# A change to a kernel

A Trainium2 kernel in raw Bass. Each change is traced through the code before it is run; then its result is given, and at the end why.

## The inputs

The reference program's inputs, by name, type and shape:

~~~text
x: float32 [4, 256, 256]
ctx_512: float32 [4, 256, 64]
g_xattn: float32 [1]
g_ffn: float32 [1]
L0_xattn_W0: float32 [8, 64, 32]
L0_xattn_a_self0: float32 [8, 32]
L0_xattn_a_neigh0: float32 [8, 32]
L0_xattn_b0: float32 [8, 32]
L0_xattn_W1: float32 [8, 256, 32]
L0_xattn_a_self1: float32 [8, 32]
L0_xattn_a_neigh1: float32 [8, 32]
L0_xattn_b1: float32 [8, 32]
L0_ffn_Wg1: float32 [8, 256]
L0_ffn_Wg2: float32 [8, 8]
L0_ffn_Wup: float32 [8, 128, 256]
L0_ffn_bup: float32 [8, 128]
L0_ffn_Wdown: float32 [8, 256, 128]
L0_ffn_bdown: float32 [8, 256]
~~~

## The kernel

This version passes the check below. Parts that the changes do not touch are left out, as marked.

~~~python
from contextlib import ExitStack
import numpy as np
import concourse.bass as bass
from concourse import mybir
ALU = mybir.AluOpType
ACT = mybir.ActivationFunctionType
AX = mybir.AxisListType
F32 = mybir.dt.float32
F32R = mybir.dt.float32r
BF16 = mybir.dt.bfloat16
I32 = mybir.dt.int32
U32 = mybir.dt.uint32
P = 128
B, N, D = 4, 256, 256
FIN = 64
H, FO = 8, 32
E, HE = 8, 128
T = B * N
NT = T // P
C = N // P
STEPS = B * E
PICK_LAG = 8
DOWN_LAG = PICK_LAG + 3
SILU_SLOTS = PICK_LAG + 2
HID_SLOTS = 4
WQ = 4
EQ = E // WQ
WARM_UP = 16
EPS = 1e-5
MASK = 1e10
LRELU = 0.2
PK_W0, PK_B0, PK_GATE, PK_BUP, PK_WG1, PK_WG2 = 0, 256, 258, 260, 268, 284
PK = PK_WG2 + E * E
def build(nc, x, ctx_in, ctx_t, small, w1, bias_2, b0_r, b1_r, wup, wdown, bdown_2, check_w, avec, out):
    with ExitStack() as stack:
        def sb(name, shape, dt=F32):
            return stack.enter_context(nc.sbuf_tensor(name, shape, dt))
        def sem(name):
            return stack.enter_context(nc.semaphore(name))
        x_sb = sb("x_sb", [P, NT, D])
        ctx_sb = sb("ctx_sb", [P, NT, FIN])
        small_sb = sb("small_sb", [P, PK])
# ... lines 43 to 47 left out
        gates = sb("gates", [P, 2])
# ... lines 49 to 58 left out
        wdown_hi, wdown_lo = sb("wdown_hi", [P, E, D], F32R), sb("wdown_lo", [P, E, D], F32R)
# ... lines 60 to 70 left out
        top = sb("top", [P, NT, 8])
        onehot = sb("onehot", [P, NT, N], BF16)
# ... lines 73 to 115 left out
        hid_hi, hid_lo = sb("hid_hi", [P, HID_SLOTS, N], F32R), sb("hid_lo", [P, HID_SLOTS, N], F32R)
        out_sb = sb("out_sb", [P, NT, D])
        pick_f = out_sb[0:2 * E, 0:E * P // D, :].rearrange("k a (b n) -> k (a b) n", n=P)
        def slots(t):
            flat = t.rearrange("p b c n -> p (b c n)") if len(t.shape) == 4 else t.rearrange("p a b -> p (a b)")
            return [flat[:, k * C * N:(k + 1) * C * N].rearrange("p (c n) -> p c n", c=C) for k in range(4)]
# ... lines 122 to 137 left out
        bank = stack.enter_context(nc.psum_tensor("bank", [P, 8, 512], F32))
        TURN, ONCE, TWICE, FEAT0, FEAT1 = (2, 0, 2, 0), 4, 5, (6, 7, 6, 7), (1, 3, 6, 7)
        XT, ROUTE, UP, PICK, DOWN = 0, 2, (4, 5), (1, 3), (6, 7)
# ... lines 141 to 143 left out
        raw_zero, ident_bf_rdy, ident_rdy, pick_raw, pick_rdy, consts_rdy, ones_r_rdy, gates_rdy, bias_zero = (
            sem(n) for n in ("raw_zero", "ident_bf_rdy", "ident_rdy", "pick_raw", "pick_rdy", "consts_rdy", "ones_r_rdy",
                             "gates_rdy", "bias_zero"))
        ctx_hi_rdy, ctx_lo_rdy, w0_hi_rdy, w0_lo_rdy, w1_hi_rdy, w1_lo_rdy, wup_hi_rdy, wup_lo_rdy = (
            sem(n) for n in ("ctx_hi_rdy", "ctx_lo_rdy", "w0_hi_rdy", "w0_lo_rdy", "w1_hi_rdy", "w1_lo_rdy", "wup_hi_rdy",
                             "wup_lo_rdy"))
        wdown_hi_rdy, wdown_lo_rdy, bdown_hi_rdy, bdown_lo_rdy, wg1_hi_rdy, wg1_lo_rdy, bias_hi_rdy, bias_rdy = (
            sem(n) for n in ("wdown_hi_rdy", "wdown_lo_rdy", "bdown_hi_rdy", "bdown_lo_rdy", "wg1_hi_rdy", "wg1_lo_rdy",
                             "bias_hi_rdy", "bias_rdy"))
        top_rdy, onehot_rdy, turn_mm, onehot_t_rdy, once_mm, once_rdy, twice_mm, twice_rdy = (
            sem(n) for n in ("top_rdy", "onehot_rdy", "turn_mm", "onehot_t_rdy", "once_mm", "once_rdy", "twice_mm",
                             "twice_rdy"))
        feat0_mm, neg0_rdy, exp0_rdy, h1_rdy, h1_hi_rdy, h1_lo_rdy = (
            sem(n) for n in ("feat0_mm", "neg0_rdy", "exp0_rdy", "h1_rdy", "h1_hi_rdy", "h1_lo_rdy"))
        feat1_mm, neg1_rdy, exp1_rdy, elu1_rdy, xa_rdy = (
            sem(n) for n in ("feat1_mm", "neg1_rdy", "exp1_rdy", "elu1_rdy", "xa_rdy"))
        peaks_part, peaks_rdy, peaks_all_rdy, check_step, xsq_rdy, flag_step, good_rdy, flag_rdy = (
# ... lines 161 to 167 left out
        up_mm, pick_mm, silu_rdy, hid_rdy, hid_hi_rdy, hid_lo_rdy, down_mm, out_rdy, stored = (
            sem(n) for n in ("up_mm", "pick_mm", "silu_rdy", "hid_rdy", "hid_hi_rdy", "hid_lo_rdy", "down_mm", "out_rdy",
                             "stored"))
# ... lines 171 to 177 left out
        VEC_HEAD = 5
        VEC_LAYER = 4 + H * VEC_HEAD
        VEC_GRAPH = 6 + 2 * VEC_LAYER
        LOGIT_STEPS = 2 + C
        SCORE_STEPS = 9
        def pair(b):
            return slice(C * b, C * b + C)
        def act_out(n):
            k = n % SILU_SLOTS
            return elu_exp[:, k // C, k % C, :] if k < B * C else act_more[:, k - B * C, :]
        def turned_bank(b):
            return bank[:, TURN[b], 0:N].bitcast(BF16).rearrange("p (c n) -> p c n", c=C)
        def both(k):
            return bank[:, k, :].rearrange("p (c n) -> p c n", c=C)
        def quarter(q):
            return slice(q * EQ * HE, (q + 1) * EQ * HE), slice(q * EQ, (q + 1) * EQ)
        def on_general(eng, body):
            eng.wait_ge(flag_rdy, 1)
            v = eng.value_load(flag[0:1, 0:1])
            with eng.If(v != 0):
                body()
            with eng.Else():
                eng.wait_ge(flag_rdy, 1)
            eng.wait_ge(flag_rdy, 1)
        @block.sync
        def _(sp):
            def load_x(b):
                sp.dma_start(x_sb[:, pair(b), :], x[b].rearrange("(c p) d -> p c d", p=P)).then_inc(x_in[b], 16)
            load_x(0)
            load_x(1)
            sp.dma_start(small_sb[:], small).then_inc(small_ld, 16)
            sp.wait_ge(bias_zero, 1)
            sp.dma_start(bias_sb[0:33:32, :, :], bias_2).then_inc(bias_ld, 16)
            load_x(2)
            load_x(3)
            sp.dma_start(w1_sb[:], w1).then_inc(w1_ld, 16)
            sp.dma_start(wup_sb[:], wup).then_inc(wup_ld, 16)
            sp.dma_start(wdown_sb[:], wdown).then_inc(wdown_ld, 16)
            sp.dma_start(bdown_sb[:], bdown_2).then_inc(bdown_ld, 16)
            sp.dma_start(check_sb[:], check_w).then_inc(check_ld, 16)
            sp.dma_start(a_sb[:], avec.rearrange("k h o -> h k o")).then_inc(check_ld, 16)
            def store(run):
                for b in range(B):
                    sp.wait_ge(out_rdy, NT * run + C * (b + 1))
                    sp.dma_start(out[b].rearrange("(c p) d -> p c d", p=P), out_sb[:, pair(b), :]).then_inc(stored, 16)
                sp.wait_ge(stored, 16 * B * (run + 1))
            store(0)
            def general():
                sp.dma_start(b_bc[:, 0, :], b0_r.broadcast_to([P, H * FO])).then_inc(g_bc_ld, 16)
                sp.dma_start(b_bc[:, 1, :], b1_r.broadcast_to([P, H * FO])).then_inc(g_bc_ld, 16)
                for k in range(4):
                    sp.dma_start(a_bc[k][:, 0, :], avec[k].rearrange("h o -> (h o)").rearrange("(a n) -> a n", a=1)
                                 .broadcast_to([P, H * FO])).then_inc(g_bc_ld, 16)
                with sp.Fori(0, B) as b:
                    sp.wait_ge(g_xa, b + 1)
                    sp.dma_start(ctxt_b, ctx_t[:, bass.ds(b * N, N)]).then_inc(g_graph_ld, 16)
                store(1)
            on_general(sp, general)
        def row_power(pool, run, b):
            nb = run * B + b
            pool.wait_ge(mv_rdy, (nb + 1) * C)
            nc.gpsimd.tensor_scalar(veps[:, pair(b)], mv[:, pair(b), 1], EPS, None, ALU.add).then_inc(veps_rdy, 1)
            pool.wait_ge(veps_rdy, nb + 1)
            nc.gpsimd.tensor_tensor(rstd[:, pair(b)], veps[:, pair(b)], powers[:, 0:C], ALU.pow).then_inc(rstd_rdy, 1)
        def scores(pool, run, b):
            nb = run * B + b
            r = pair(b)
            done = [nb * SCORE_STEPS]
            def link(ins, chained=True):
                done[0] += 1
                ins.then_inc(score_step, 1)
                if chained:
                    pool.wait_ge(score_step, done[0])
            pool.wait_ge(lidx_rdy, C * (nb + 1))
            link(nc.gpsimd.tensor_copy(lidx_f[:, r, 0:2], lidx[:, r, 0:2]))
            pool.wait_ge(lth_rdy, nb + 1)
            link(nc.gpsimd.tensor_scalar(prob[:, 0, r], lth[:, r], 0.5, 0.5, ALU.mult, ALU.add), False)
            link(nc.gpsimd.tensor_scalar(prob[:, 1, r], lth[:, r], -0.5, 0.5, ALU.mult, ALU.add))
            for k in range(2):
                for t in range(C * b, C * b + C):
                    link(nc.gpsimd.tensor_scalar(hit[:, k, t, :], expert_no[:], lidx_f[:, t, k:k + 1], prob[:, k, t:t + 1],
                                                 ALU.is_equal, ALU.mult), k == 1 and t == C * b + C - 1)
            link(nc.gpsimd.tensor_tensor(score[:, r, :], hit[:, 0, r, :], hit[:, 1, r, :], ALU.add))
            link(nc.gpsimd.tensor_copy(score_hi[:, r, :], score[:, r, :]))
            if run >= 1:
                pool.wait_ge(score_mm, run * B)
            nc.gpsimd.tensor_copy(score_parts[:, r, 0:E], score_hi[:, r, :].bitcast(F32)).then_inc(score_rdy, 1)
            nc.gpsimd.tensor_tensor(score_parts[:, r, E:2 * E], score[:, r, :], score_hi[:, r, :].bitcast(F32),
                                    ALU.subtract).then_inc(score_rdy, 1)
            assert done[0] == (nb + 1) * SCORE_STEPS
        @block.gpsimd
        def _(pool):
            nc.gpsimd.memset(ident_bf[:], 0.0).then_inc(raw_zero, 1)
            nc.gpsimd.memset(pick_f, 0.0).then_inc(raw_zero, 1)
            nc.gpsimd.memset(ident[:], 0.0).then_inc(raw_zero, 1)
            pool.wait_ge(raw_zero, 1)
            nc.gpsimd.affine_select(out=ident_bf[:], in_=ident_bf[:], compare_op=ALU.not_equal, fill=1.0, base=0,
# ... lines 275 to 283 left out
            nc.gpsimd.iota(expert_no[:], pattern=[[1, E]], base=0, channel_multiplier=0,
                           allow_small_or_imprecise_dtypes=True).then_inc(consts_rdy, 1)
            nc.gpsimd.memset(ones[:], 1.0).then_inc(consts_rdy, 1)
            nc.gpsimd.memset(powers[:, 0:NT], -0.5).then_inc(consts_rdy, 1)
            nc.gpsimd.memset(powers[:, NT:2 * NT], 0.5).then_inc(consts_rdy, 1)
            pool.wait_ge(consts_rdy, 4)
            for t in range(C * (B - 1), NT):
                pool.wait_ge(top_rdy, t + 1)
                nc.gpsimd.tensor_scalar(onehot[:, t, :], x_sb[:, t, :], top[:, t, 0:1], None, ALU.is_equal).then_inc(onehot_rdy, 1)
            pool.wait_ge(w1_hi_rdy, 1)
            nc.gpsimd.tensor_tensor(w1_lo[:], w1_sb[:], w1_hi[:].bitcast(F32), ALU.subtract).then_inc(w1_lo_rdy, 1)
            def wup_part(q):
                cols, _ = quarter(q)
                pool.wait_ge(wup_hi_rdy, q + 1)
                nc.gpsimd.tensor_tensor(wup_lo[:, :, cols], wup_sb[:, :, cols], wup_hi[:, :, cols].bitcast(F32),
                                        ALU.subtract).then_inc(wup_lo_rdy, 1)
            def wdown_part(q):
                _, es = quarter(q)
                pool.wait_ge(wdown_hi_rdy, q + 1)
                nc.gpsimd.tensor_tensor(wdown_lo[:, es, :], wdown_sb[:, es, :], wdown_hi[:, es, :].bitcast(F32),
                                        ALU.subtract).then_inc(wdown_lo_rdy, 1)
            wup_part(0)
            row_power(pool, 0, 0)
            wup_part(1)
            wup_part(2)
            row_power(pool, 0, 1)
            wup_part(3)
            scores(pool, 0, 0)
            row_power(pool, 0, 2)
            wdown_part(0)
            row_power(pool, 0, 3)
            for q in range(1, WQ):
                wdown_part(q)
            scores(pool, 0, 1)
            done = [0]
            def link(ins):
                done[0] += 1
                ins.then_inc(check_step, 1)
                pool.wait_ge(check_step, done[0])
            def tt(o, a, b, op):
                link(nc.gpsimd.tensor_tensor(o, a, b, op))
            def ts(o, a, *rest):
                link(nc.gpsimd.tensor_scalar(o, a, *rest))
            def check_bound():
                pool.wait_ge(peaks_rdy, 1)
                nc.gpsimd.partition_all_reduce(peaks_all[:], peaks[:], P, bass.bass_isa.ReduceOp.max).then_inc(peaks_all_rdy, 1)
                pool.wait_ge(peaks_all_rdy, 1)
                cmax, c0, c1, as0, an0, as1, an1, b0max = (peaks_all[:, k:k + 1] for k in range(8))
# ... lines 332 to 361 left out
            def general():
                for b in range(B):
                    row_power(pool, 1, b)
                for b in range(B):
                    scores(pool, 1, b)
            on_general(pool, general)
        def act_xt(act, run, b):
            act.wait_ge(xt_mm, run * B + b + 1)
            nc.scalar.copy(xt_hi[:, b, :, :], both(XT)).then_inc(xt_hi_rdy, 1)
        def act_gate(act, run, b):
            act.wait_ge(gate_in_rdy, run * B + b + 1)
            nc.scalar.activation(gate_h[:, pair(b), :], gate_in[:, pair(b), :], ACT.Tanh).then_inc(gate_h_rdy, 1)
        def act_diff(act, run, b):
            act.wait_ge(ldiff_rdy, run * B + b + 1)
            nc.scalar.activation(lth[:, pair(b)], ldiff[:, pair(b)], ACT.Tanh, scale=0.5).then_inc(lth_rdy, 1)
        def act_silu(act, run, k):
            n = run * STEPS + k
            act.wait_ge(up_mm, n + 1)
            if n >= SILU_SLOTS:
                act.wait_ge(hid_rdy, n - SILU_SLOTS + 1)
            elif n % C == 0 and n < B * C:
                act.wait_ge(xa_rdy, n // C + 1)
            nc.scalar.activation(act_out(n), bank[:, UP[n % 2], 0:N], ACT.Silu,
                                 bias=bup_sb[:, k % E:k % E + 1]).then_inc(silu_rdy, 1)
        def act_hid(act, run, k):
            n = run * STEPS + k
            act.wait_ge(hid_rdy, n + 1)
            if n >= HID_SLOTS:
                act.wait_ge(down_mm, n - HID_SLOTS + 1)
            nc.scalar.copy(hid_hi[:, n % HID_SLOTS, :], hid[:, n % 2, :]).then_inc(hid_hi_rdy, 1)
        def act_experts(act, run, extra):
            for i in range(STEPS + PICK_LAG):
                b, e = i // E, i % E
                if i < STEPS:
                    act_silu(act, run, i)
                    if b >= 1 and e == 2:
                        act_gate(act, run, b)
                    if e == (3 if b >= 1 else 1):
                        act_diff(act, run, b)
                for step in extra.get(i, ()):
                    step()
                if i >= PICK_LAG:
                    act_hid(act, run, i - PICK_LAG)
                if e == 4 and b + 1 < B:
                    act_xt(act, run, b + 1)
                if run == 0 and 12 <= i < 12 + NT:
                    t = i - 12
                    nc.scalar.activation(out_sq(t), x_sb[:, t, :], ACT.Square, accum_out=xsq[:, t:t + 1]).then_inc(xsq_rdy, 1)
        def out_sq(t):
            return h1[:, t // 2, t % 2, :]
        @block.scalar
        def _(act):
# ... lines 414 to 417 left out
            def turned(b):
                act.wait_ge(turn_mm, b + 1)
                nc.scalar.copy(onehot_t[:, b, :, :], turned_bank(b)).then_inc(onehot_t_rdy, 1)
            def once_copy(b):
                act.wait_ge(once_mm, b + 1)
                nc.scalar.copy(once[:, b, :, :], bank[:, ONCE, 0:N].rearrange("p (c n) -> p c n", c=C)).then_inc(once_rdy, 1)
            def twice_copy(b):
                act.wait_ge(twice_mm, b + 1)
                nc.scalar.copy(twice[:, b, :], bank[:, TWICE, 0:N]).then_inc(twice_rdy, 1)
            def minus0(b):
                act.wait_ge(feat0_mm, b + 1)
                nc.scalar.activation(elu_exp[:, b, :, :], both(FEAT0[b]), ACT.Relu, scale=-1.0).then_inc(neg0_rdy, 1)
            def exp0(b):
                act.wait_ge(neg0_rdy, b + 1)
                nc.scalar.activation(elu_exp[:, b, :, :], elu_exp[:, b, :, :], ACT.Exp, scale=-1.0).then_inc(exp0_rdy, 1)
            def h1_part(b):
                act.wait_ge(h1_rdy, b + 1)
                nc.scalar.copy(h1_hi[:, b, :, :], h1[:, b, :, :]).then_inc(h1_hi_rdy, 1)
            def minus1(b):
                act.wait_ge(feat1_mm, b + 1)
                nc.scalar.activation(elu_exp[:, b, :, :], both(FEAT1[b]), ACT.Relu, scale=-1.0).then_inc(neg1_rdy, 1)
            def exp1(b):
                act.wait_ge(neg1_rdy, b + 1)
                nc.scalar.activation(elu_exp[:, b, :, :], elu_exp[:, b, :, :], ACT.Exp, scale=-1.0).then_inc(exp1_rdy, 1)
            def wup_part(q):
                cols, _ = quarter(q)
                act.wait_ge(wup_ld, 16)
                nc.scalar.copy(wup_hi[:, :, cols], wup_sb[:, :, cols]).then_inc(wup_hi_rdy, 1)
            def wdown_part(q):
                _, es = quarter(q)
                act.wait_ge(wdown_ld, 16)
                nc.scalar.copy(wdown_hi[:, es, :], wdown_sb[:, es, :]).then_inc(wdown_hi_rdy, 1)
            turned(0)
            act.wait_ge(small_ld, 16)
            nc.scalar.copy(w0_hi[:], w0_sb).then_inc(w0_hi_rdy, 1)
            once_copy(0)
            act.wait_ge(bias_ld, 16)
            nc.scalar.copy(bias_parts[:], bias_sb[:]).then_inc(bias_hi_rdy, 1)
            turned(1)
            twice_copy(0)
            once_copy(1)
            turned(2)
            act.wait_ge(w1_ld, 16)
            nc.scalar.copy(w1_hi[:], w1_sb[:]).then_inc(w1_hi_rdy, 1)
            nc.scalar.activation(gates[:], small_sb[:, PK_GATE:PK_BUP], ACT.Tanh).then_inc(gates_rdy, 1)
            minus0(0)
            exp0(0)
            twice_copy(1)
            once_copy(2)
            turned(3)
            h1_part(0)
            twice_copy(2)
            minus0(1)
            exp0(1)
            once_copy(3)
            wup_part(0)
            h1_part(1)
            minus1(0)
            twice_copy(3)
            exp1(0)
            minus0(2)
            exp0(2)
            minus0(3)
            h1_part(2)
            exp0(3)
            minus1(1)
            exp1(1)
            wup_part(1)
            h1_part(3)
            minus1(2)
            act_xt(act, 0, 0)
            exp1(2)
            wup_part(2)
            wup_part(3)
            minus1(3)
            exp1(3)
            act_gate(act, 0, 0)
            act_experts(act, 0, {2 + 2 * q: [lambda q=q: wdown_part(q)] for q in range(WQ)})
            def general():
                with act.Fori(0, B) as b:
                    act.wait_ge(g_vec, b * VEC_GRAPH + 1)
                    nc.scalar.activation(grstd[:], gve[:], ACT.Sqrt).then_inc(g_sqrt, 1)
                    for l in range(2):
                        act.wait_ge(g_feat_mm, b * 2 + (l + 1))
                        nc.scalar.copy(feat, bank[:, 0, :]).then_inc(g_feat, 1)
                        with act.Fori(0, H) as h:
                            turn = b * (2 * H) + h + (l * H + 1)
                            act.wait_ge(g_max, turn)
                            for c in range(C):
                                nc.scalar.activation(pr[:, c, :], sc2[:, c, :], ACT.Exp, bias=nmax[:, c:c + 1],
                                                     accum_out=psum_p[:, c:c + 1]).then_inc(g_exp, 1)
                            act.wait_ge(g_alpha_mm, turn)
                            nc.scalar.copy(alpha_t, bank[:, 2, :]).then_inc(g_alpha_t, 1)
                        act.wait_ge(g_z, b * 2 + (l + 1))
                        nc.scalar.activation(gneg, gz, ACT.Relu, scale=-1.0).then_inc(g_neg, 1)
                        act.wait_ge(g_neg, b * 2 + (l + 1))
                        nc.scalar.activation(gexp, gneg, ACT.Exp, scale=-1.0).then_inc(g_zexp, 1)
                        if l == 0:
                            act.wait_ge(g_h_mm, b + 1)
                            nc.scalar.copy(gh_t, bank[:, 4, :]).then_inc(g_h_t, 1)
                act_xt(act, 1, 0)
                act_gate(act, 1, 0)
                act_experts(act, 1, {})
            on_general(act, general)
        def pe_xt(pe, run, b):
            nb = run * B + b
            if nb == 0:
                pe.wait_ge(ident_rdy, 1)
            else:
                pe.wait_ge(xt_lo_rdy, nb)
            pe.wait_ge(xn_rdy, C * (nb + 1))
            for c in range(C):
                for t in range(C):
                    mm = nc.tensor.transpose(both(XT)[:, c, t * P:(t + 1) * P], xn[:, C * b + t, c * P:(c + 1) * P], ident[:])
            mm.then_inc(xt_mm, 1)
# ... lines 533 to 546 left out
        def pe_score(pe, run, b):
            pe.wait_ge(score_rdy, 2 * (run * B + b + 1))
            for t in range(C):
                mm = nc.tensor.transpose(bank[0:2 * E, ROUTE, t * P:(t + 1) * P], score_parts[:, C * b + t, :], ident[:])
            mm.then_inc(score_mm, 1)
# ... lines 552 to 579 left out
        def pe_down(pe, run, k):
# ... lines 581 to 589 left out
            if e == 0 and nb >= 2:
                pe.wait_ge(out_rdy, (nb - 1) * C)
            pe.wait_ge(hid_hi_rdy, n + 1)
            pe.wait_ge(hid_lo_rdy, n + 1)
            for t in range(C):
                dst = bank[:, DOWN[b % 2], t * D:(t + 1) * D]
                part = slice(t * P, (t + 1) * P)
                if e == 0:
                    nc.tensor.matmul(dst, score_t[:, b, part], bdown_hi[:], start=(t == 0), stop=False, skip_group_check=True)
                    nc.tensor.matmul(dst, score_t[:, b, part], bdown_lo[:], start=False, stop=False, skip_group_check=True)
                nc.tensor.matmul(dst, hid_hi[:, n % HID_SLOTS, part], wdown_hi[:, e, :], start=False, stop=False, skip_group_check=True)
                nc.tensor.matmul(dst, hid_hi[:, n % HID_SLOTS, part], wdown_lo[:, e, :], start=False, stop=False, skip_group_check=True)
                mm = nc.tensor.matmul(dst, hid_lo[:, n % HID_SLOTS, part], wdown_hi[:, e, :], start=False,
                                      stop=(e == E - 1), skip_group_check=True)
            mm.then_inc(down_mm, 1)
        def pe_experts(pe, run):
            for i in range(STEPS + DOWN_LAG):
                b, e = i // E, i % E
                if i < STEPS:
                    pe_up(pe, run, i)
                if PICK_LAG <= i < STEPS + PICK_LAG:
                    pe_pick(pe, run, i - PICK_LAG)
                if e == 0 and 1 <= b < B:
                    pe_gate(pe, run, b)
                if i >= DOWN_LAG:
                    pe_down(pe, run, i - DOWN_LAG)
                if e == 4 and b + 1 < B:
                    pe_xt(pe, run, b + 1)
                if e == 7 and b < B:
                    pe_score(pe, run, b)
        @block.tensor
        def _(pe):
            def turn(b):
                if b == 0:
                    pe.wait_ge(ident_bf_rdy, 1)
                if b >= 2:
                    pe.wait_ge(onehot_t_rdy, b - 1)
                pe.wait_ge(onehot_rdy, C * (b + 1))
                for i in range(C):
                    for j in range(C):
                        mm = nc.tensor.transpose(turned_bank(b)[:, j, i * P:(i + 1) * P],
                                                 onehot[:, C * b + i, j * P:(j + 1) * P], ident_bf[:])
                mm.then_inc(turn_mm, 1)
            def once_part(b):
                if b == 0:
                    pe.wait_ge(ctx_lo_rdy, 1)
                else:
                    pe.wait_ge(once_rdy, b)
                pe.wait_ge(onehot_t_rdy, b + 1)
                for i in range(C):
                    for j in range(C):
                        mm = nc.tensor.matmul(bank[:, ONCE, i * P:(i + 1) * P], onehot_t[:, b, j, i * P:(i + 1) * P],
                                              ctx_parts[:, C * b + j, :], start=(j == 0), stop=(j == C - 1))
                mm.then_inc(once_mm, 1)
            def twice_part(b):
                if b >= 1:
                    pe.wait_ge(twice_rdy, b)
                pe.wait_ge(once_rdy, b + 1)
                for j in range(C):
                    mm = nc.tensor.matmul(bank[:, TWICE, 0:N], once[:, b, j, :], onehot_t[:, b, j, :],
                                          start=(j == 0), stop=(j == C - 1))
                mm.then_inc(twice_mm, 1)
            def feat0(b):
                if b == 0:
                    pe.wait_ge(w0_lo_rdy, 1)
                    pe.wait_ge(bias_rdy, 1)
                if b >= 2:
                    pe.wait_ge(h1_rdy, b - 1)
                pe.wait_ge(twice_rdy, b + 1)
                for c in range(C):
                    dst = bank[:, FEAT0[b], c * N:(c + 1) * N]
                    nc.tensor.matmul(dst, bias_parts[:, 0, c * P:(c + 1) * P], ones_r[:], start=True, stop=False)
                    nc.tensor.matmul(dst, w0_hi[:, c * P:(c + 1) * P], twice[:, b, :], start=False, stop=False)
                    mm = nc.tensor.matmul(dst, w0_lo[:, c * P:(c + 1) * P], twice[:, b, :], start=False, stop=True)
                mm.then_inc(feat0_mm, 1)
            def feat1(b):
                if b == 0:
                    pe.wait_ge(w1_lo_rdy, 1)
                pe.wait_ge(h1_lo_rdy, b + 1)
                for t in range(C):
                    dst = bank[:, FEAT1[b], t * D:(t + 1) * D]
                    nc.tensor.matmul(dst, ones_r[:, 0:P], bias_parts[:, 1, :], start=True, stop=False)
                    for c in range(C):
                        rows = slice(t * P, (t + 1) * P)
                        nc.tensor.matmul(dst, h1_hi[:, b, c, rows], w1_hi[:, c, :], start=False, stop=False)
                        nc.tensor.matmul(dst, h1_hi[:, b, c, rows], w1_lo[:, c, :], start=False, stop=False)
                        mm = nc.tensor.matmul(dst, h1_lo[:, b, c, rows], w1_hi[:, c, :], start=False, stop=(c == C - 1))
                mm.then_inc(feat1_mm, 1)
            pe.wait_ge(ones_r_rdy, 1)
            for _ in range(WARM_UP):
                nc.tensor.matmul(bank[:, UP[0], 0:N], ones_r[:, 0:P], ones_r[:], start=True, stop=True)
            turn(0)
            turn(1)
            once_part(0)
            twice_part(0)
            once_part(1)
            turn(2)
            feat0(0)
            twice_part(1)
            once_part(2)
            turn(3)
            twice_part(2)
            feat0(1)
            once_part(3)
            feat1(0)
            twice_part(3)
            feat0(2)
            feat0(3)
            feat1(1)
            feat1(2)
            pe_xt(pe, 0, 0)
            feat1(3)
            pe_gate(pe, 0, 0)
            pe_experts(pe, 0)
            def general():
                with pe.Fori(0, B) as b:
                    for l in range(2):
                        if l == 0:
                            pe.wait_ge(g_graph_ld, b * 16 + 16)
                        else:
                            pe.wait_ge(g_h_t, b + 1)
                        for j in range(C):
                            dst = bank[:, 0, j * D:(j + 1) * D]
                            if l == 0:
                                mm = nc.tensor.matmul(dst, ctxt_b[:, j * P:(j + 1) * P], w0_sb[0:FIN, :], start=True, stop=True)
                            else:
                                for c in range(C):
                                    mm = nc.tensor.matmul(dst, gh_t[:, c, j * P:(j + 1) * P], w1_sb[:, c, :],
                                                          start=(c == 0), stop=(c == C - 1))
                        mm.then_inc(g_feat_mm, 1)
                        with pe.Fori(0, H) as h:
                            turn = b * (2 * H) + h + (l * H + 1)
                            pe.wait_ge(g_diag, turn)
                            for j in range(C):
                                mm = nc.tensor.matmul(bank[:, 1, j * P:(j + 1) * P], ones[:], diag[:, j, :],
                                                      start=True, stop=True)
                            mm.then_inc(g_row_mm, 1)
                            pe.wait_ge(g_alpha, turn * 2)
                            for i in range(C):
                                for j in range(C):
                                    mm = nc.tensor.transpose(bank[:, 2, j * N + i * P:j * N + (i + 1) * P],
                                                             alpha[:, i, j * P:(j + 1) * P], ident[:])
                            mm.then_inc(g_alpha_mm, 1)
                            pe.wait_ge(g_alpha_t, turn)
                            for i in range(C):
                                for j in range(C):
                                    mm = nc.tensor.matmul(bank[:, 3, bass.ds(h * FO + i * D, FO)],
                                                          alpha_t[:, j, i * P:(i + 1) * P],
                                                          feat[:, j, bass.ds(h * FO, FO)],
                                                          start=(j == 0), stop=(j == C - 1))
                            mm.then_inc(g_out_mm, 1)
                        if l == 0:
                            pe.wait_ge(g_h, b * 2 + 1)
                            for i in range(C):
                                for c in range(C):
                                    mm = nc.tensor.transpose(bank[:, 4, c * N + i * P:c * N + (i + 1) * P],
                                                             gh[:, i, c * P:(c + 1) * P], ident[:])
                            mm.then_inc(g_h_mm, 1)
                pe_xt(pe, 1, 0)
                pe_gate(pe, 1, 0)
                pe_experts(pe, 1)
            on_general(pe, general)
        def dve_stats(dve, run, b):
            for t in range(C * b, C * b + C):
                nc.vector.bn_stats(stat[:, t, :], xa[:, t, :]).then_inc(stat_rdy, 1)
            for t in range(C * b, C * b + C):
                dve.wait_ge(stat_rdy, NT * run + t + 1)
                nc.vector.bn_aggr(mv[:, t, :], stat[:, t, :]).then_inc(mv_rdy, 1)
        def dve_norm(dve, run, b):
            dve.wait_ge(rstd_rdy, run * B + b + 1)
            for t in range(C * b, C * b + C):
                nc.vector.tensor_scalar(xn[:, t, :], xa[:, t, :], mv[:, t, 0:1], rstd[:, t:t + 1],
                                        ALU.subtract, ALU.mult).then_inc(xn_rdy, 1)
        def dve_xt(dve, run, b):
            dve.wait_ge(xt_hi_rdy, run * B + b + 1)
            nc.vector.tensor_tensor(xt_lo[:, b, :, :], both(XT), xt_hi[:, b, :, :].bitcast(F32), ALU.subtract).then_inc(xt_lo_rdy, 1)
        def dve_gate_sum(dve, run, b):
            dve.wait_ge(gate_mm, run * B + b + 1)
            nc.vector.tensor_reduce(gate_in[:, pair(b), :],
                                    bank[:, ROUTE, 0:C * 2 * E].rearrange("p (t k e) -> p t e k", t=C, k=2),
                                    AX.X, ALU.add).then_inc(gate_in_rdy, 1)
        def dve_logits(dve, run, b):
            nb = run * B + b
            r = pair(b)
            done = [nb * LOGIT_STEPS]
            def link(ins, chained=True):
                done[0] += 1
                ins.then_inc(logit_step, 1)
                if chained:
                    dve.wait_ge(logit_step, done[0])
            dve.wait_ge(gate_h_rdy, nb + 1)
            link(nc.vector.tensor_tensor(gate_prod[:],
                                         gate_h[:, r, :].rearrange("p t (a k) -> p t a k", a=1).broadcast_to([P, C, E, E]),
                                         wg2_sb.rearrange("p (a e) k -> p a e k", a=1).broadcast_to([P, C, E, E]), ALU.mult))
            link(nc.vector.tensor_reduce(logits[:, r, :], gate_prod[:], AX.X, ALU.add))
            for t in range(C * b, C * b + C):
                link(nc.vector.max(ltop[:, t, :], logits[:, t, :]), t == C * b + C - 1)
            nc.vector.tensor_tensor(ldiff[:, r], ltop[:, r, 0], ltop[:, r, 1], ALU.subtract).then_inc(ldiff_rdy, 1)
            for t in range(C * b, C * b + C):
                nc.vector.max_index(lidx[:, t, :], ltop[:, t, :], logits[:, t, :]).then_inc(lidx_rdy, 1)
            assert done[0] == (nb + 1) * LOGIT_STEPS
        def dve_scores(dve, run, b):
            dve.wait_ge(score_mm, run * B + b + 1)
            nc.vector.tensor_copy(score_t[:, b, :], bank[0:2 * E, ROUTE, 0:N]).then_inc(score_t_rdy, 1)
        def dve_weigh(dve, run, k):
            n = run * STEPS + k
            dve.wait_ge(silu_rdy, n + 1)
            dve.wait_ge(pick_mm, n + 1)
            if n >= 2:
                dve.wait_ge(hid_hi_rdy, n - 1)
                dve.wait_ge(hid_lo_rdy, n - 1)
            nc.vector.tensor_tensor(hid[:, n % 2, :], act_out(n), bank[:, PICK[n % 2], 0:N],
                                    ALU.mult).then_inc(hid_rdy, 1)
        def dve_weigh_lo(dve, run, k):
            n = run * STEPS + k
            dve.wait_ge(hid_hi_rdy, n + 1)
            if n >= HID_SLOTS:
                dve.wait_ge(down_mm, n - HID_SLOTS + 1)
            nc.vector.tensor_tensor(hid_lo[:, n % HID_SLOTS, :], hid[:, n % 2, :], hid_hi[:, n % HID_SLOTS, :].bitcast(F32),
                                    ALU.subtract).then_inc(hid_lo_rdy, 1)
        def dve_finish(dve, run, b):
            dve.wait_ge(down_mm, (run * B + b + 1) * E)
            if run == 1 and b == 0:
                dve.wait_ge(stored, 16 * B)
            for t in range(C):
                nc.vector.scalar_tensor_tensor(out=out_sb[:, C * b + t, :], in0=bank[:, DOWN[b % 2], t * D:(t + 1) * D],
                                               scalar=gates[:, 1:2], in1=xa[:, C * b + t, :],
                                               op0=ALU.mult, op1=ALU.add).then_inc(out_rdy, 1)
        def dve_experts(dve, run, extra):
            for i in range(STEPS + PICK_LAG + 1):
                b, e = i // E, i % E
                if PICK_LAG <= i < STEPS + PICK_LAG:
# ... lines 822 to 840 left out
        def _(dve):
            nc.vector.memset(ones_r[:].bitcast(F32), 1.0).then_inc(ones_r_rdy, 1)
            nc.vector.memset(bias_sb[:], 0.0).then_inc(bias_zero, 1)
            nc.vector.memset(peaks[:], 0.0).then_inc(peaks_part, 1)
            def rows_top(b):
                dve.wait_ge(x_in[b], 16)
                for t in range(C * b, C * b + C):
                    nc.vector.max(top[:, t, :], x_sb[:, t, :]).then_inc(top_rdy, 1)
                for t in range(C * b, C * b + C if b < B - 1 else C * b):
                    dve.wait_ge(top_rdy, t + 1)
                    nc.vector.tensor_scalar(onehot[:, t, :], x_sb[:, t, :], top[:, t, 0:1], None,
                                            ALU.is_equal).then_inc(onehot_rdy, 1)
            def elu0(b):
                dve.wait_ge(exp0_rdy, b + 1)
                nc.vector.scalar_tensor_tensor(out=h1[:, b, :, :], in0=elu_exp[:, b, :, :], scalar=-1.0,
                                               in1=both(FEAT0[b]), op0=ALU.add, op1=ALU.max).then_inc(h1_rdy, 1)
            def elu0_lo(b):
                dve.wait_ge(h1_hi_rdy, b + 1)
                nc.vector.tensor_tensor(h1_lo[:, b, :, :], h1[:, b, :, :], h1_hi[:, b, :, :].bitcast(F32),
                                        ALU.subtract).then_inc(h1_lo_rdy, 1)
            def elu1(b):
                dve.wait_ge(exp1_rdy, b + 1)
                nc.vector.scalar_tensor_tensor(out=elu_exp[:, b, :, :], in0=elu_exp[:, b, :, :], scalar=-1.0,
                                               in1=both(FEAT1[b]), op0=ALU.add, op1=ALU.max).then_inc(elu1_rdy, 1)
            def gated(b):
                dve.wait_ge(elu1_rdy, b + 1)
                if b == 0:
                    dve.wait_ge(gates_rdy, 1)
                nc.vector.scalar_tensor_tensor(out=xa[:, pair(b), :], in0=elu_exp[:, b, :, :], scalar=gates[:, 0:1],
                                               in1=x_sb[:, pair(b), :], op0=ALU.mult, op1=ALU.add).then_inc(xa_rdy, 1)
            def stats(b):
                dve.wait_ge(xa_rdy, b + 1)
                dve_stats(dve, 0, b)
            rows_top(0)
            dve.wait_ge(ctx_hi_rdy, 1)
            nc.vector.tensor_tensor(ctx_parts[:, :, FIN:2 * FIN], ctx_sb[:], ctx_parts[:, :, 0:FIN].bitcast(F32),
                                    ALU.subtract).then_inc(ctx_lo_rdy, 1)
            rows_top(1)
            dve.wait_ge(small_ld, 16)
            dve.wait_ge(w0_hi_rdy, 1)
            nc.vector.tensor_tensor(w0_lo[:], w0_sb, w0_hi[:].bitcast(F32), ALU.subtract).then_inc(w0_lo_rdy, 1)
            rows_top(2)
            dve.wait_ge(bias_hi_rdy, 1)
            nc.vector.tensor_tensor(bias_parts[32:33, :, :], bias_sb[32:33, :, :], bias_parts[32:33, :, :].bitcast(F32),
                                    ALU.subtract).then_inc(bias_rdy, 1)
            rows_top(3)
            nc.vector.tensor_copy(wg1_parts[:, :, 0:E], wg1_sb).then_inc(wg1_hi_rdy, 1)
            dve.wait_ge(wg1_hi_rdy, 1)
            nc.vector.tensor_tensor(wg1_parts[:, :, E:2 * E], wg1_sb, wg1_parts[:, :, 0:E].bitcast(F32),
                                    ALU.subtract).then_inc(wg1_lo_rdy, 1)
            dve.wait_ge(pick_raw, 2)
            nc.vector.tensor_copy(pick[:], pick_f).then_inc(pick_rdy, 1)
            elu0(0)
            elu0_lo(0)
            dve.wait_ge(bdown_ld, 16)
            nc.vector.tensor_copy(bdown_hi[:], bdown_sb[:]).then_inc(bdown_hi_rdy, 1)
            elu0(1)
            dve.wait_ge(bdown_hi_rdy, 1)
            nc.vector.tensor_tensor(bdown_lo[:], bdown_sb[:], bdown_hi[:].bitcast(F32), ALU.subtract).then_inc(bdown_lo_rdy, 1)
            elu0_lo(1)
            elu1(0)
            gated(0)
            elu0(2)
            stats(0)
            elu0_lo(2)
            elu0(3)
            dve_norm(dve, 0, 0)
            elu1(1)
            elu0_lo(3)
            gated(1)
            dve_xt(dve, 0, 0)
            elu1(2)
            stats(1)
            dve_gate_sum(dve, 0, 0)
            elu1(3)
            dve_logits(dve, 0, 0)
            gated(2)
            dve_norm(dve, 0, 1)
            def check_peaks():
                w0t = check_sb[:, 0:C * FIN].rearrange("p (c k) -> p c k", c=C)
                w1t = check_sb[:, C * FIN:].rearrange("p (c k) -> p c k", c=C)
                dve.wait_ge(check_ld, 32)
                dve.wait_ge(peaks_part, 1)
                nc.vector.tensor_reduce(peaks[:, 0:1], ctx_sb[:], AX.XY, ALU.max, apply_absolute_value=True).then_inc(peaks_part, 1)
                nc.vector.tensor_reduce(colsum[:, 0:2], w0t, AX.X, ALU.add, apply_absolute_value=True).then_inc(peaks_part, 1)
                nc.vector.tensor_reduce(colsum[:, 2:4], w1t, AX.X, ALU.add, apply_absolute_value=True).then_inc(peaks_part, 1)
                nc.vector.tensor_reduce(peaks[0:H, 3:7], a_sb[:], AX.X, ALU.add, apply_absolute_value=True).then_inc(peaks_part, 1)
                nc.vector.tensor_reduce(peaks[:, 7:8], b0_sb, AX.X, ALU.max, apply_absolute_value=True).then_inc(peaks_part, 1)
                dve.wait_ge(peaks_part, 6)
                nc.vector.tensor_reduce(peaks[:, 1:3], colsum[:].rearrange("p (k c) -> p k c", c=2), AX.X, ALU.max
                                        ).then_inc(peaks_rdy, 1)
            def check_flag():
                dve.wait_ge(good_rdy, 1)
                nc.vector.tensor_reduce(flag_f[:], good_all[:], AX.X, ALU.min).then_inc(flag_step, 1)
                dve.wait_ge(flag_step, 1)
                nc.vector.tensor_scalar(flag_f[:], flag_f[:], float(P), None, ALU.is_lt).then_inc(flag_step, 1)
                dve.wait_ge(flag_step, 2)
                nc.vector.tensor_copy(flag[:], flag_f[:]).then_inc(flag_rdy, 1)
# ... lines 939 to 949 left out
                    def link(ins, base):
                        ins.then_inc(g_vec, 1)
                        dve.wait_ge(g_vec, base)
# ... lines 953 to 1013 left out
_OUT = ("out", (B, N, D))
def kernel(x, ctx_512, g_xattn, g_ffn, L0_xattn_W0, L0_xattn_a_self0, L0_xattn_a_neigh0, L0_xattn_b0, L0_xattn_W1,
# ... lines 1016 to 1019 left out
    def a(v):
        return np.asarray(v)
    def by_partition(v):
        return v.reshape(-1, P, v.shape[-1]).transpose(1, 0, 2).reshape(P, -1)
# ... lines 1024 to 1053 left out
    for name, v in arrays.items():
        feed[f"in_{name}"] = np.ascontiguousarray(v)
        args.append(nc.dram_tensor(f"in_{name}", v.shape, mybir.dt.from_np(v.dtype), kind="ExternalInput").ap())
    args.append(nc.dram_tensor(_OUT[0], _OUT[1], F32, kind="ExternalOutput").ap())
# ... lines 1058 to 1065 left out
~~~

## The check

Each version is built for the chip and then run in the instruction-level simulator with its race detector on. The run must end, and the outputs must be finite and agree with the reference within bounds. A version can fail by a data race, a semaphore race, a deadlock, NaN or inf, wrong values, a read of memory that it has not written, or a refusal by the build. The simulator fills memory that was never written with NaN and refuses most reads of bytes that still belong to an earlier tile.

## Change 1, to the kernel above

~~~diff
--- before.py
+++ after.py
@@ -150,8 +150,8 @@
         wdown_hi_rdy, wdown_lo_rdy, bdown_hi_rdy, bdown_lo_rdy, wg1_hi_rdy, wg1_lo_rdy, bias_hi_rdy, bias_rdy = (
             sem(n) for n in ("wdown_hi_rdy", "wdown_lo_rdy", "bdown_hi_rdy", "bdown_lo_rdy", "wg1_hi_rdy", "wg1_lo_rdy",
                              "bias_hi_rdy", "bias_rdy"))
-        top_rdy, onehot_rdy, turn_mm, onehot_t_rdy, once_mm, once_rdy, twice_mm, twice_rdy = (
-            sem(n) for n in ("top_rdy", "onehot_rdy", "turn_mm", "onehot_t_rdy", "once_mm", "once_rdy", "twice_mm",
+        top_rdy, onehot_rdy, onehot2_rdy, turn_mm, onehot_t_rdy, once_mm, once_rdy, twice_mm, twice_rdy = (
+            sem(n) for n in ("top_rdy", "onehot_rdy", "onehot2_rdy", "turn_mm", "onehot_t_rdy", "once_mm", "once_rdy", "twice_mm",
                              "twice_rdy"))
         feat0_mm, neg0_rdy, exp0_rdy, h1_rdy, h1_hi_rdy, h1_lo_rdy = (
             sem(n) for n in ("feat0_mm", "neg0_rdy", "exp0_rdy", "h1_rdy", "h1_hi_rdy", "h1_lo_rdy"))
@@ -217,10 +217,13 @@
             sp.dma_start(check_sb[:], check_w).then_inc(check_ld, 16)
             sp.dma_start(a_sb[:], avec.rearrange("k h o -> h k o")).then_inc(check_ld, 16)
             def store(run):
-                for b in range(B):
+                for b in range(B - 1):
                     sp.wait_ge(out_rdy, NT * run + C * (b + 1))
                     sp.dma_start(out[b].rearrange("(c p) d -> p c d", p=P), out_sb[:, pair(b), :]).then_inc(stored, 16)
-                sp.wait_ge(stored, 16 * B * (run + 1))
+                for t in range(C):
+                    sp.wait_ge(out_rdy, NT * (run + 1) - C + t + 1)
+                    sp.dma_start(out[B - 1, t * P:(t + 1) * P, :], out_sb[:, NT - C + t, :]).then_inc(stored, 16)
+                sp.wait_ge(stored, 16 * (B - 1 + C) * (run + 1))
             store(0)
             def general():
                 sp.dma_start(b_bc[:, 0, :], b0_r.broadcast_to([P, H * FO])).then_inc(g_bc_ld, 16)
@@ -287,9 +290,10 @@
             nc.gpsimd.memset(powers[:, 0:NT], -0.5).then_inc(consts_rdy, 1)
             nc.gpsimd.memset(powers[:, NT:2 * NT], 0.5).then_inc(consts_rdy, 1)
             pool.wait_ge(consts_rdy, 4)
-            for t in range(C * (B - 1), NT):
+            for t in range(2 * C, 3 * C):
                 pool.wait_ge(top_rdy, t + 1)
-                nc.gpsimd.tensor_scalar(onehot[:, t, :], x_sb[:, t, :], top[:, t, 0:1], None, ALU.is_equal).then_inc(onehot_rdy, 1)
+                nc.gpsimd.tensor_scalar(onehot[:, t, :], x_sb[:, t, :], top[:, t, 0:1], None,
+                                        ALU.is_equal).then_inc(onehot2_rdy, 1)
             pool.wait_ge(w1_hi_rdy, 1)
             nc.gpsimd.tensor_tensor(w1_lo[:], w1_sb[:], w1_hi[:].bitcast(F32), ALU.subtract).then_inc(w1_lo_rdy, 1)
             def wup_part(q):
@@ -303,11 +307,11 @@
                 nc.gpsimd.tensor_tensor(wdown_lo[:, es, :], wdown_sb[:, es, :], wdown_hi[:, es, :].bitcast(F32),
                                         ALU.subtract).then_inc(wdown_lo_rdy, 1)
             wup_part(0)
+            wup_part(1)
             row_power(pool, 0, 0)
-            wup_part(1)
             wup_part(2)
+            wup_part(3)
             row_power(pool, 0, 1)
-            wup_part(3)
             scores(pool, 0, 0)
             row_power(pool, 0, 2)
             wdown_part(0)
@@ -387,7 +391,7 @@
             n = run * STEPS + k
             act.wait_ge(hid_rdy, n + 1)
             if n >= HID_SLOTS:
-                act.wait_ge(down_mm, n - HID_SLOTS + 1)
+                act.wait_ge(down_mm, C * (n - HID_SLOTS + 1))
             nc.scalar.copy(hid_hi[:, n % HID_SLOTS, :], hid[:, n % 2, :]).then_inc(hid_hi_rdy, 1)
         def act_experts(act, run, extra):
             for i in range(STEPS + PICK_LAG):
@@ -450,45 +454,45 @@
             turned(0)
             act.wait_ge(small_ld, 16)
             nc.scalar.copy(w0_hi[:], w0_sb).then_inc(w0_hi_rdy, 1)
-            once_copy(0)
             act.wait_ge(bias_ld, 16)
             nc.scalar.copy(bias_parts[:], bias_sb[:]).then_inc(bias_hi_rdy, 1)
+            once_copy(0)
             turned(1)
             twice_copy(0)
-            once_copy(1)
-            turned(2)
             act.wait_ge(w1_ld, 16)
             nc.scalar.copy(w1_hi[:], w1_sb[:]).then_inc(w1_hi_rdy, 1)
-            nc.scalar.activation(gates[:], small_sb[:, PK_GATE:PK_BUP], ACT.Tanh).then_inc(gates_rdy, 1)
+            once_copy(1)
             minus0(0)
+            twice_copy(1)
             exp0(0)
-            twice_copy(1)
-            once_copy(2)
+            turned(2)
             turned(3)
             h1_part(0)
+            nc.scalar.activation(gates[:], small_sb[:, PK_GATE:PK_BUP], ACT.Tanh).then_inc(gates_rdy, 1)
+            once_copy(2)
+            wup_part(0)
+            minus0(1)
+            once_copy(3)
+            exp0(1)
+            wup_part(1)
+            minus1(0)
             twice_copy(2)
-            minus0(1)
-            exp0(1)
-            once_copy(3)
-            wup_part(0)
+            exp1(0)
             h1_part(1)
-            minus1(0)
+            minus0(2)
             twice_copy(3)
-            exp1(0)
-            minus0(2)
             exp0(2)
+            wup_part(2)
             minus0(3)
             h1_part(2)
             exp0(3)
+            wup_part(3)
             minus1(1)
+            h1_part(3)
             exp1(1)
-            wup_part(1)
-            h1_part(3)
             minus1(2)
             act_xt(act, 0, 0)
             exp1(2)
-            wup_part(2)
-            wup_part(3)
             minus1(3)
             exp1(3)
             act_gate(act, 0, 0)
@@ -599,9 +603,8 @@
                     nc.tensor.matmul(dst, score_t[:, b, part], bdown_lo[:], start=False, stop=False, skip_group_check=True)
                 nc.tensor.matmul(dst, hid_hi[:, n % HID_SLOTS, part], wdown_hi[:, e, :], start=False, stop=False, skip_group_check=True)
                 nc.tensor.matmul(dst, hid_hi[:, n % HID_SLOTS, part], wdown_lo[:, e, :], start=False, stop=False, skip_group_check=True)
-                mm = nc.tensor.matmul(dst, hid_lo[:, n % HID_SLOTS, part], wdown_hi[:, e, :], start=False,
-                                      stop=(e == E - 1), skip_group_check=True)
-            mm.then_inc(down_mm, 1)
+                nc.tensor.matmul(dst, hid_lo[:, n % HID_SLOTS, part], wdown_hi[:, e, :], start=False,
+                                 stop=(e == E - 1), skip_group_check=True).then_inc(down_mm, 1)
         def pe_experts(pe, run):
             for i in range(STEPS + DOWN_LAG):
                 b, e = i // E, i % E
@@ -624,7 +627,10 @@
                     pe.wait_ge(ident_bf_rdy, 1)
                 if b >= 2:
                     pe.wait_ge(onehot_t_rdy, b - 1)
-                pe.wait_ge(onehot_rdy, C * (b + 1))
+                if b == 2:
+                    pe.wait_ge(onehot2_rdy, C)
+                else:
+                    pe.wait_ge(onehot_rdy, C * (b + 1 - b // 3))
                 for i in range(C):
                     for j in range(C):
                         mm = nc.tensor.transpose(turned_bank(b)[:, j, i * P:(i + 1) * P],
@@ -679,21 +685,21 @@
             for _ in range(WARM_UP):
                 nc.tensor.matmul(bank[:, UP[0], 0:N], ones_r[:, 0:P], ones_r[:], start=True, stop=True)
             turn(0)
+            once_part(0)
             turn(1)
-            once_part(0)
             twice_part(0)
             once_part(1)
-            turn(2)
             feat0(0)
             twice_part(1)
+            turn(2)
+            turn(3)
+            feat0(1)
             once_part(2)
-            turn(3)
-            twice_part(2)
-            feat0(1)
             once_part(3)
             feat1(0)
+            twice_part(2)
+            feat0(2)
             twice_part(3)
-            feat0(2)
             feat0(3)
             feat1(1)
             feat1(2)
@@ -804,14 +810,14 @@
             n = run * STEPS + k
             dve.wait_ge(hid_hi_rdy, n + 1)
             if n >= HID_SLOTS:
-                dve.wait_ge(down_mm, n - HID_SLOTS + 1)
+                dve.wait_ge(down_mm, C * (n - HID_SLOTS + 1))
             nc.vector.tensor_tensor(hid_lo[:, n % HID_SLOTS, :], hid[:, n % 2, :], hid_hi[:, n % HID_SLOTS, :].bitcast(F32),
                                     ALU.subtract).then_inc(hid_lo_rdy, 1)
         def dve_finish(dve, run, b):
-            dve.wait_ge(down_mm, (run * B + b + 1) * E)
             if run == 1 and b == 0:
-                dve.wait_ge(stored, 16 * B)
+                dve.wait_ge(stored, 16 * (B - 1 + C))
             for t in range(C):
+                dve.wait_ge(down_mm, C * ((run * B + b + 1) * E - 1) + t + 1)
                 nc.vector.scalar_tensor_tensor(out=out_sb[:, C * b + t, :], in0=bank[:, DOWN[b % 2], t * D:(t + 1) * D],
                                                scalar=gates[:, 1:2], in1=xa[:, C * b + t, :],
                                                op0=ALU.mult, op1=ALU.add).then_inc(out_rdy, 1)
@@ -846,7 +852,8 @@
                 dve.wait_ge(x_in[b], 16)
                 for t in range(C * b, C * b + C):
                     nc.vector.max(top[:, t, :], x_sb[:, t, :]).then_inc(top_rdy, 1)
-                for t in range(C * b, C * b + C if b < B - 1 else C * b):
+            def rows_onehot(b):
+                for t in range(C * b, C * b + C):
                     dve.wait_ge(top_rdy, t + 1)
                     nc.vector.tensor_scalar(onehot[:, t, :], x_sb[:, t, :], top[:, t, 0:1], None,
                                             ALU.is_equal).then_inc(onehot_rdy, 1)
@@ -872,18 +879,21 @@
                 dve.wait_ge(xa_rdy, b + 1)
                 dve_stats(dve, 0, b)
             rows_top(0)
+            rows_onehot(0)
             dve.wait_ge(ctx_hi_rdy, 1)
             nc.vector.tensor_tensor(ctx_parts[:, :, FIN:2 * FIN], ctx_sb[:], ctx_parts[:, :, 0:FIN].bitcast(F32),
                                     ALU.subtract).then_inc(ctx_lo_rdy, 1)
             rows_top(1)
+            rows_onehot(1)
             dve.wait_ge(small_ld, 16)
             dve.wait_ge(w0_hi_rdy, 1)
             nc.vector.tensor_tensor(w0_lo[:], w0_sb, w0_hi[:].bitcast(F32), ALU.subtract).then_inc(w0_lo_rdy, 1)
             rows_top(2)
+            rows_top(3)
             dve.wait_ge(bias_hi_rdy, 1)
             nc.vector.tensor_tensor(bias_parts[32:33, :, :], bias_sb[32:33, :, :], bias_parts[32:33, :, :].bitcast(F32),
                                     ALU.subtract).then_inc(bias_rdy, 1)
-            rows_top(3)
+            rows_onehot(3)
             nc.vector.tensor_copy(wg1_parts[:, :, 0:E], wg1_sb).then_inc(wg1_hi_rdy, 1)
             dve.wait_ge(wg1_hi_rdy, 1)
             nc.vector.tensor_tensor(wg1_parts[:, :, E:2 * E], wg1_sb, wg1_parts[:, :, 0:E].bitcast(F32),
@@ -897,25 +907,25 @@
             elu0(1)
             dve.wait_ge(bdown_hi_rdy, 1)
             nc.vector.tensor_tensor(bdown_lo[:], bdown_sb[:], bdown_hi[:].bitcast(F32), ALU.subtract).then_inc(bdown_lo_rdy, 1)
+            elu1(0)
             elu0_lo(1)
-            elu1(0)
             gated(0)
             elu0(2)
             stats(0)
             elu0_lo(2)
             elu0(3)
             dve_norm(dve, 0, 0)
+            elu0_lo(3)
             elu1(1)
-            elu0_lo(3)
-            gated(1)
             dve_xt(dve, 0, 0)
             elu1(2)
+            gated(1)
+            dve_gate_sum(dve, 0, 0)
             stats(1)
-            dve_gate_sum(dve, 0, 0)
+            dve_logits(dve, 0, 0)
             elu1(3)
-            dve_logits(dve, 0, 0)
+            dve_norm(dve, 0, 1)
             gated(2)
-            dve_norm(dve, 0, 1)
             def check_peaks():
                 w0t = check_sb[:, 0:C * FIN].rearrange("p (c k) -> p c k", c=C)
                 w1t = check_sb[:, C * FIN:].rearrange("p (c k) -> p c k", c=C)
~~~

### Trace

Step 1. The diff in its order.
- `onehot2_rdy` is a new semaphore.
- `store` sends batches 0..2 whole and batch 3 as C=2 row tiles; the final wait becomes 16*(B-1+C)=80 per run.
- Pool builds one-hots 4, 5 instead of 6, 7 and increments `onehot2_rdy`.
- Pool moves `wup_part(1)` and `wup_part(3)` ahead of the two `row_power` calls.
- `act_hid` waits C*(n-3) on `down_mm`.
- The scalar prologue is reordered: banks 0, 2, 4, 5, 6, 7, 1, 3 and `gates`.
- `pe_down` increments `down_mm` once per t.
- `turn` waits `onehot2_rdy` for b=2, otherwise C*(b+1-b//3).
- The PE prologue is reordered.
- `dve_weigh_lo` waits C*(n-3). `dve_finish` waits per t and its run-1 `stored` wait is 80.
- `rows_top` is split into `rows_top` and `rows_onehot`; the vector prologue is reordered.

Step 2. One-hot counts. DVE increments `onehot_rdy` for t=0,1 (2), t=2,3 (4) and t=6,7 (6). `turn(0)` waits 2, `turn(1)` waits 4, and `turn(3)` waits 2*(3+1-1)=6. Pool alone increments `onehot2_rdy` to 2 and `turn(2)` waits C=2. Each semaphore has one incrementing engine. Pool reads `top[:, 4]` after `top_rdy` 5 and `top[:, 5]` after 6; those come from `rows_top(2)`, itself behind `x_in[2]`. `rows_onehot(3)` waits 7 and 8, after `rows_top(3)`. The operands are the same as in the moved instructions, so they are legal.

Step 3. Stores. Does the batch-3 tile store go too early? For run 0 the waits are 8-2+0+1=7 and 8, and the sources are `out_sb` tiles 6 and 7, produced by the 7th and 8th `out_rdy` increments. The destination rows 0..127 and 128..255 match "(c p)". DMAs issued: 3+2=5, giving 80. Run 1 ends at 160, and `dve_finish` of run 1 waits `16 * (B - 1 + C)`=80. Consistent.

Step 4. Could the prologue orders form a cycle? Following the four queues:
- PE `turn(0)`, `once_part(0)`, `turn(1)`, `twice_part(0)`, `once_part(1)`. Scalar serves `turned(0)`, `once_copy(0)`, `turned(1)`, `twice_copy(0)`, `once_copy(1)` in a compatible order.
- `feat0(0)` needs `w0_lo_rdy` and `bias_rdy`. DVE reaches both after `rows_top(3)`, which needs only a load. Then come scalar `minus0(0)`, PE `twice_part(1)`, scalar `twice_copy(1)` and `exp0(0)`.
- PE `turn(2)` needs `onehot_t_rdy` 1, `turn(3)` needs 2. `turned(2)` and `turned(3)` follow.
- DVE `elu0(0)` feeds `h1_part(0)`, then `elu0_lo(0)`. PE `feat0(1)` needs `twice_rdy` 2; `once_part(2)` and `once_part(3)` match `once_copy(2)`, `minus0(1)` and `once_copy(3)`.
- `feat1(0)` needs `h1_lo_rdy` 1, available. Scalar goes on to `minus1(0)`, `twice_copy(2)`, `exp1(0)`. `h1_part(1)` needs `elu0(1)`, fed by `exp0(1)`.
- `feat0(2)` needs `twice_rdy` 3 and `h1_rdy` 1. `twice_part(3)` needs `once_rdy` 4. `feat0(3)` needs `twice_rdy` 4 and `h1_rdy` 2.
- `h1_part(2)` needs `elu0(2)`, behind `elu1(0)`, `elu0_lo(1)`, `gated(0)`; all are fed by earlier scalar work, `gates` included.
- `h1_part(3)` needs `elu0(3)`, behind `elu0_lo(2)`, whose `h1_hi_rdy` 3 is earlier on scalar.
- Pool `row_power(0,0)` needs `wup_hi_rdy` 2, and `row_power(0,1)` needs 4; scalar's `wup_part(3)` stands before `minus1(1)` and needs only a load. So `dve_norm(0,0)` and `pe_xt` proceed.
- `dve_xt` needs `act_xt`, ahead of `exp1(2)`; `feat1(3)` needs `elu0_lo(3)`, ahead of both.
- `act_gate(0)` precedes `dve_logits(0)`, and `dve_norm(0,1)` follows `stats(1)`.
No cycle in the printed part. The waits of `pe_gate` are not shown.

Step 5. Bank reuse in the prologue. Bank 2: `turn(2)` waits `onehot_t_rdy` 1. Bank 0: `turn(3)` waits 2, and `pe_xt` follows `once_part(3)`, which waited 4. Bank 4: `twice_part(3)` waited `once_rdy` 4 before any UP matmul. Bank 5: `feat0(3)` waited `twice_rdy` 4. Banks 6 and 7: `feat0(2)`/`feat0(3)` wait `h1_rdy` 1 and 2; `feat1(2)`/`feat1(3)` wait `h1_lo_rdy` 3 and 4, which follow `elu0(2)` and `elu0(3)`. Bank 3: `gated(1)` waits `elu1_rdy` 2 before `dve_logits(0)`, which feeds the first score. `elu1(3)`, now after the logits, reads bank 7; the first DOWN write there is n=8, whose `hid` comes from a much later DVE instruction. The opening waits of `pe_down` and `pe_pick` are left out.

Step 6. `down_mm` slot counts. Step n leaves the count at 2(n+1). `act_hid` at n=4 waits 2, meaning step 0 complete; at n=31 it waits 56, meaning step 27 complete. `dve_weigh_lo` is the same. Both t halves of the slot's former step are finished, so slot reuse is covered. Run 1, n=32, waits 58, step 28. Good.

Step 7. `dve_finish` thresholds. For nb=0 they are 2*(8-1)+0+1=15 and 16. For nb=3 they are 2*31+1=63 and 64. Increment 63 belongs to step 31, t=0, and 64 to t=1. The columns are right: t=0 covers 0:256, t=1 covers 256:512. Are the values of t=0 final at 63? Yes, that matmul has `stop=(e == E - 1)`, and t=1 names other columns.

Step 8. Is the bank free, though? `dst = bank[:, DOWN[b % 2], t * D:(t + 1) * D]` puts both halves in one 2 KiB bank: 256 fp32 each. After increment 63 PE goes straight on to three matmuls of t=1 into bank 7, partitions 0..127, with no wait between. The DVE instruction released by 63 reads `in0=bank[:, DOWN[b % 2], t * D:(t + 1) * D]`, bank 7, the same partitions. The Trainium skill's PSUM page says a TensorE write and a VectorE read on one bank and quadrant collide even at disjoint columns, and the hardware neither arbitrates nor stalls. The old `down_mm` wait at (nb+1)*E with one increment per step held DVE back until both halves were written.

Step 9. Could another wait order the pair? For batch 0, `dve_weigh_lo(11)` waits 16, which could cover it if `dve_finish(0)` stands later in `dve_experts`; that placement is not fully printed. For batch 3 it cannot: the largest `down_mm` wait in `dve_weigh_lo` in run 0 is 56 at n=31. The 64 wait comes only after the t=0 read has issued. `hid` and `hid_lo` waits concern inputs made before step 31. PE's t=1 matmuls wait for nothing from this DVE read, either. So neither direction is ordered, and three matmuls start just as the semaphore releases DVE, so an overlap in time is the normal case.

Step 10. Remaining place: `gates` is written later on scalar, but `gated(0)` waits `gates_rdy`. `dve_norm(0,1)` now precedes `gated(2)`; its tiles 2, 3 depend on `stats(1)` only, and `rstd_rdy` 2 covers it.

Step 11. Ranking. The reorderings, the new semaphore and the store split close. The one fault is the per-half finish: the vector read of bank 7 at `down_mm` 63 against TensorE's t=1 writes to bank 7, unordered on every schedule of the last batch. The values would likely be right if only bytes counted, which is the remaining route to a pass. A PSUM bank conflict is forecast.

Verdict before the run: it fails with a data race (chance of passing: 27 in 100).

### Result

The version failed with a data race.

~~~text
PsumBankConflict: PSUM bank conflict (core 0): DVE READ(bank) and the earlier PE WRITE(bank) both use PSUM bank 7, partitions 0-31, and nothing orders them: the earlier instruction is PE instruction #624 and engine DVE is only synchronized with PE instructions through #621.
Prior Instruction I-1833 :  PE Matmult out=[dt.float32@bank_set+3840:[[4096, 128], [1, 256]]] in=[dt.float32r@wdown_hi_set+1792:[[2048, 128], [1, 256]], dt.float32r@hid_lo_set+896:[[1024, 128], [1, 128]]] start_tensor_calc=False stop_tensor_calc=True tile_size=(128, 128) tile_position=(0, 0)  update:S[down_mm]++1
Current Instruction I-3083 : DVE TensorScalarPtr wait:S[down_mm]>=63 out=[dt.float32@out_sb_set+1536:[[2048, 128], [1, 256]]] in=[dt.float32@bank_set+3584:[[4096, 128], [1, 256]], dt.float32@gates_set+1:[[2, 128], [1, 1]], dt.float32@xa_set+1536:[[2048, 128], [1, 256]]] op0=AluOpType.mult reverse0=False op1=AluOpType.add reverse1=False apply_transpose=False is_tensor_scalar_addr=False is_scalar_tensor_tensor=True is_tensor_tensor_scan=False negate_second_output=False  update:S[out_rdy]++1
~~~

## Trying a fix

Steps 8 and 9 found it: the wait `S[down_mm]>=63` covers PE through #621, while #624 writes bank 7 at +3840 beside DVE's read at +3584. A repair can have both reads wait for the batch's last increment, 64 here; the per-tile stores can stay.

~~~diff
--- before.py
+++ after.py
@@ -817,6 +817,6 @@
             if run == 1 and b == 0:
                 dve.wait_ge(stored, 16 * (B - 1 + C))
+            dve.wait_ge(down_mm, C * (run * B + b + 1) * E)
             for t in range(C):
-                dve.wait_ge(down_mm, C * ((run * B + b + 1) * E - 1) + t + 1)
                 nc.vector.scalar_tensor_tensor(out=out_sb[:, C * b + t, :], in0=bank[:, DOWN[b % 2], t * D:(t + 1) * D],
                                                scalar=gates[:, 1:2], in1=xa[:, C * b + t, :],
~~~

The new wait asks for 16, 32, 48 and 64 in run 0, so every matmul of the batch precedes both bank reads. PE reaches 64 before it needs anything from the last finish, so no cycle arises. The `out_rdy` counts and the 80 on `stored` are unchanged. The small remaining risk is a second fault in the stores, in the flag check or in left-out lines that the first failure hid. Chance of passing: 93 in 100.

The patched version passed the check.

The run confirms the cause: with both reads behind the whole batch the check passes, though the patched version was not run on a chip. The patch cures the fault. It gives up the finish of t=0 during the t=1 matmuls, while the per-tile stores stay. Every printed `down_mm` wait is now a multiple of C, so one increment per step with waits divided by C would also serve.

## Why change 1 failed

The deciding rule is the bank rule on the Trainium skill's PSUM page: two engines are kept apart per bank and quadrant, not per address.

A chip would be harmed too where the accesses overlap, which is likely here: the page measures a collision error even at disjoint columns, and mostly wrong read data.

The trace in hindsight. The forecast was right. Step 8 decided it, and step 9 picked batch 3, the batch in the message. Recounted: thresholds 15, 16, 63 and 64, slot waits 2, 56 and 58, and store totals 80 and 160 all hold.

One false detail, in step 4: "DVE reaches both after `rows_top(3)`". The `w0_lo_rdy` instruction stands before `rows_top(2)`; only the `bias_rdy` one comes after `rows_top(3)`. The absence of a cycle is unaffected.

Step 9's cover for batch 0 rested on the left-out part of `dve_experts`, and steps 4 and 5 left `pe_gate`, `pe_pick` and the opening of `pe_down` open. The patched version keeps the reordered prologues, the `onehot2_rdy` counts, the split store and the per-half increments with their slot waits, so the check accepts those together.

To carry over. When a completion count is split so that a reader can start on one half of a result, check whether the other half is still being written in the same PSUM bank and 32-partition quadrant; disjoint columns do not keep TensorE and VectorE apart.
